# A change to a kernel

A Trainium2 kernel in Tile for eight cores. Each change is traced through the code before it is run; then its result is given, and at the end why.

## The inputs

From the reference program:

~~~python
kernel_name = 'mk_seq_postln_d2_jaxref_r4_6b682e'
~~~

The reference program's inputs, by name, type and shape, before any split over the cores:

~~~text
L0_attn_x: bfloat16 [8, 1024, 256]
L0_attn_qkv_weight: bfloat16 [768, 256]
L0_attn_proj_weight: bfloat16 [256, 256]
L0_attn_proj_bias: bfloat16 [256]
L0_ffn_router_w: bfloat16 [8, 256]
L0_ffn_router_b: bfloat16 [8]
L0_ffn_experts_inter: bfloat16 [7, 256, 1024]
L0_ffn_experts_out: bfloat16 [7, 1024, 256]
L1_attn_W_q: bfloat16 [256, 256]
L1_attn_W_k: bfloat16 [256, 256]
L1_attn_W_v: bfloat16 [256, 256]
L1_attn_b_q: bfloat16 [256]
L1_attn_b_k: bfloat16 [256]
L1_attn_b_v: bfloat16 [256]
L1_ffn_gate: bfloat16 [8, 256]
L1_ffn_corr_bias: bfloat16 [8]
L1_ffn_w1: bfloat16 [8, 128, 128]
L1_ffn_w2: bfloat16 [8, 128, 128]
L1_ffn_fc1_w: bfloat16 [128, 256]
L1_ffn_fc2_w: bfloat16 [256, 128]
L1_ffn_up_w: bfloat16 [1024, 256]
L1_ffn_down_w: bfloat16 [256, 1024]
~~~

## The kernel

This version passes the check below. Parts that the changes do not touch are left out, as marked.

~~~python
from contextlib import ExitStack
import numpy as np
import ml_dtypes
import concourse.bass as bass
from concourse import mybir
from concourse.kernels.custom_comms.mesh import tile_mesh_allgather_device, tile_mesh_alltoall_device
from concourse.replica_groups import get_cc_xor_peer_info
GROUPS = [list(range(8))]
F = mybir.ActivationFunctionType
A = mybir.AluOpType
X = mybir.AxisListType.X
F32, BF, F16 = mybir.dt.float32, mybir.dt.bfloat16, mybir.dt.float16
U32 = mybir.dt.uint32
E = mybir.EngineType
CH = ((0, 4), (4, 2), (6, 1), (7, 1))
S = 160
NS = 7 * S
NK = (NS + 127) // 128
CAP = 1024.0
def input_shard_spec():
    return {}
def _consts():
    eye = np.eye(128)
    tri = np.triu(np.ones((128, 128)), 1)
    ones = np.ones((128, 128))
    blk = np.kron(np.eye(16), np.ones((8, 8)))
    blk16 = np.kron(np.eye(16), np.ones((8, 1)))
    iota = np.tile(np.arange(S)[None, :], (128, 1))
    slot = np.full((128, NK), -5.0)
    for k in range(NK):
        for p in range(128):
            s = k * 128 + p
            if s < NS:
                slot[p, k] = s % S
# ... lines 35 to 41 stand in the diff
    nc = tc.nc
    c16n, cbn, c32n, ltn = _consts()
    c16d, cbd, c32d, ltd = (nc.inline_tensor(a, name=n) for a, n in ((c16n, "k16"), (cbn, "kbf"), (c32n, "k32"), (ltn, "klt")))
    out = outs[0]
    with (
        tc.sbuf_pool(name="sb", bufs=1) as sb,
        tc.sbuf_pool(name="wk", bufs=2) as wk,
        ExitStack() as late,
        tc.tile_pool(name="dr", bufs=1, space=bass.MemoryType.DRAM) as dr,
        tc.manual_schedule(engines={E.SP}),
    ):
        moe, att, psA = ExitStack(), ExitStack(), ExitStack()
# ... lines 54 to 64 stand in the diff
                nc.scalar.activation(o, i, func)
            elif func == F.Relu:
                nc.vector.tensor_scalar(o, i, 0.0, None, op0=A.max)
            else:
                nc.vector.tensor_copy(o, i)
        def evac(o, i, func=F.Copy):
            cnt[0] += 1
            ev("a" if cnt[0] % 2 else "v", o, i, func)
        c16 = sb.tile([128, c16n.shape[1]], F16, name="c16")
        cb = sb.tile([128, cbn.shape[1]], BF, name="cb")
        c32 = sb.tile([128, c32n.shape[1]], F32, name="c32")
        lt = sb.tile([128, 8], F32, name="lt")
        eye16, tri16, ones16, iota16 = (c16[:, a:b] for a, b in ((0, 128), (128, 256), (256, 384), (384, 384 + S)))
        eyeb, onesb = cb[:, 0:128], cb[:, 128:256]
# ... lines 79 to 84 stand in the diff
        nc.scalar.dma_start(out=qkvw[:, 2:6], in_=qsrc[:, 2:6])
        nc.sync.dma_start(out=cb[:], in_=cbd[:, :])
        nc.scalar.preload_act_table_set("natural_log_exp_and_others")
        pid = nc.sync.partition_id()
        xb = ap.tile([128, 8, 256], BF, name="xb")
        xsrc = x[bass.ds(pid, 1)].rearrange("o (p t) c -> p (o t) c", t=8)
        for h in range(2):
            nc.sync.dma_start(out=xb[:, 4 * h : 4 * h + 4], in_=xsrc[:, 4 * h : 4 * h + 4])
        xi = sb.tile([128, 8, 256], BF, name="xi")
        xis = x.rearrange("b (j r) c -> j r b c", r=8)[:, bass.ds(pid, 1)].rearrange("j o b c -> j (o b) c")
        nc.scalar.dma_start(out=qkvw[:, 0:2], in_=qsrc[:, 0:2])
        for h in range(2):
            nc.sync.dma_start(out=xi[:, 4 * h : 4 * h + 4], in_=xis[:, 4 * h : 4 * h + 4])
        nc.sync.dma_start(out=c32[:], in_=c32d[:, :])
        nc.sync.dma_start(out=c16[:], in_=c16d[:, :])
        nc.sync.dma_start(out=lt[:], in_=ltd[bass.ds(pid, 1), :].to_broadcast([128, 8]))
        def load(name, shape, src, pool=None):
            t = (pool or sb).tile(shape, BF, name=name)
            nc.sync.dma_start(out=t[:], in_=src[:] if not isinstance(src, bass.AP) else src)
            return t
        projw = load("projw", [128, 2, 256], ins["L0_attn_proj_weight"].rearrange("(a p) c -> p a c", p=128))
        pb = load("pb", [1, 256], ins["L0_attn_proj_bias"].rearrange("(o c) -> o c", o=1))
        rw = load("rw", [8, 256], ins["L0_ffn_router_w"])
        rb = load("rb", [1, 8], ins["L0_ffn_router_b"].rearrange("(o c) -> o c", o=1))
        wi, wo = [], []
        def load_expert(e):
            wi.append(load(f"wi{e}", [128, 2, 1024], ins["L0_ffn_experts_inter"][e].rearrange("(a p) i -> p a i", p=128), mp))
            wo.append(load(f"wo{e}", [128, 8, 256], ins["L0_ffn_experts_out"][e].rearrange("(a p) c -> p a c", p=128), mp))
        load_expert(0)
        def transposes(dst3, blocks, ident, dt, eng=None):
            P = blocks[0].shape[0]
            t = tr16(dt)
            v = t[:, 0 : len(blocks) * P].rearrange("p (n q) -> p n q", q=P)
            for n, b in enumerate(blocks):
                nc.tensor.transpose(v[:, n, :], b, ident)
            (evac if eng is None else (lambda o, i: ev(eng, o, i)))(dst3, v)
        wqkvT = ap.tile([128, 2, 6, 128], BF, name="wqkvT")
        xbT = ap.tile([128, 2, 8, 128], BF, name="xbT")
        xiT = ap.tile([128, 2, 8, 128], BF, name="xiT")
        for c in range(2):
            transposes(wqkvT[:, c, 2:6], [qkvw[:, a, c * 128 : c * 128 + 128] for a in range(2, 6)], eyeb, BF)
# ... lines 126 to 131 left out
        vkp = [mm512() for i in range(2)]
# ... lines 133 to 135 left out
        for t in range(8):
            p = mm512()
            for c in range(2):
                nc.tensor.matmul(p[:], lhsT=xbT[:, c, t], rhs=wqkvT[:, c, 2:6].rearrange("p a q -> p (a q)"), start=(c == 0), stop=(c == 1))
            ev("av"[t % 2], kk[:, t], p[:, 0:256], F.Relu)
            ev("av"[t % 2], vv[:, t, :, 0:128], p[:, 256:512].rearrange("p (i q) -> p i q", i=2), F.Relu)
# ... lines 142 to 146 left out
        for i in range(2):
            vm = wk.tile([128, 128], F32, name="vm")
            nc.vector.scalar_tensor_tensor(vm[:], vkp[i][:, 0:128], 1.0 / 1024, blk, op0=A.mult, op1=A.mult)
            nc.vector.reduce_sum(pay[:, i, 0:8], vm[:].rearrange("p (h e) -> p e h", e=8), axis=X)
            nc.vector.tensor_scalar(pay[:, i, 8:9], vkp[i][:, 128:129], 1.0 / 1024, None, op0=A.mult)
        vka = ap.tile([128, 16, 9], F32, name="vka")
        tile_mesh_allgather_device(tc, vka[:].rearrange("p (r i) f -> p r (i f)", r=8), pay[:].rearrange("p i f -> p (i f)"), "R p f -> S p R f", replica_groups=GROUPS)
# ... lines 154 to 169 left out
        bv = load("bv", [128, 256], ins["L1_attn_b_v"].rearrange("(o c) -> o c", o=1).to_broadcast([128, 256]))
        cbias = load("cbias", [128, 8], ins["L1_ffn_corr_bias"].rearrange("(o c) -> o c", o=1).to_broadcast([128, 8]))
# ... lines 172 to 177 left out
        for h in range(2):
            for i in range(2):
                p = mm512()
                for c in range(2):
                    nc.tensor.matmul(p[:], lhsT=wqkvT[:, c, i], rhs=xiT[:, c, 4 * h : 4 * h + 4].rearrange("p a q -> p (a q)"), start=(c == 0), stop=(c == 1))
                ev("a", qT[:, i, 4 * h : 4 * h + 4].rearrange("p a q -> p (a q)"), p[:], F.Relu)
# ... lines 184 to 189 left out
        blk_h = blk16.unsqueeze(1).to_broadcast([128, 16, 16])
        nc.gpsimd.tensor_tensor(vkx[:, :, 128:144], blk_h, vka[:, :, 8:9].to_broadcast([128, 16, 16]), op=A.mult)
        for h in range(4):
            r = slice(4 * h, 4 * h + 4)
            nc.vector.tensor_tensor(
                vkx[:, r, 0:128].rearrange("p r (h e) -> p r h e", e=8),
                vka[:, r, 0:8].unsqueeze(2).to_broadcast([128, 4, 16, 8]),
                blk16.unsqueeze(1).unsqueeze(3).to_broadcast([128, 4, 16, 8]),
                op=A.mult,
# ... lines 199 to 202 left out
        for b in range(8):
            p = mm512()
# ... lines 205 to 207 left out
            nc.scalar.activation(lnd[:, b].rearrange("p (i n) -> p i n", i=2), pv[:, :, 128:144], F.Ln, bias=epsd)
            nc.scalar.activation(rec[:, b], lnd[:, b], F.Exp, scale=-1.0)
            nc.vector.tensor_tensor(
                pi[:, b].rearrange("p (i h e) -> p i h e", i=2, e=8),
                pv[:, :, 0:128].rearrange("p i (h e) -> p i h e", e=8),
                rec[:, b].rearrange("p (i h) -> p i h", i=2).unsqueeze(3).to_broadcast([128, 2, 16, 8]),
                op=A.mult,
            )
        def ln_stats(src, mv):
            st = wk.tile([128, 6], F32, name="st", bufs=4)
            nc.vector.bn_stats(st[:], src)
            nc.vector.bn_aggr(mv, st[:])
        def ln_fin(mv, n):
            l = wk.tile([128, 8], F32, name="lnl", bufs=4)
            nc.scalar.activation(l[:, 0:n], mv[:, :, 1], F.Ln, bias=epsc)
            nc.scalar.activation(mv[:, :, 1], l[:, 0:n], F.Exp, scale=-0.5)
            nc.vector.scalar_tensor_tensor(mv[:, :, 0], mv[:, :, 0], -1.0, mv[:, :, 1], op0=A.mult, op1=A.mult)
        def ln_apply(eng, dst, src, mv):
            if eng == "a":
                nc.scalar.activation(dst, src, F.Identity, bias=mv[:, 0:1], scale=mv[:, 1:2])
            else:
                nc.vector.tensor_scalar(dst, src, mv[:, 1:2], mv[:, 0:1], op0=A.mult, op1=A.add)
# ... lines 230 to 232 left out
        for h in range(2):
            for c in range(2):
                transposes(piT[:, c, 4 * h : 4 * h + 4], [pi[:, b, c * 128 : c * 128 + 128] for b in range(4 * h, 4 * h + 4)], eye16, F16, "av"[c])
        for g in range(4):
            pp = []
            for b in (2 * g, 2 * g + 1):
                p = mm512()
# ... lines 240 to 246 left out
            for b, p in pp:
                ln_apply("a", x1[:, b], p[:, 0:256], mv1[:, b])
        att.close()
        gp = moe.enter_context(tc.sbuf_pool(name="gp", bufs=1, reuse_waits="tile"))
        x1T = gp.tile([128, 2, 8, 128], F16, name="x1T")
        lgp = mm512()
        for h in range(2):
            for c in range(2):
                transposes(x1T[:, c, 4 * h : 4 * h + 4], [x1[:, b, c * 128 : c * 128 + 128] for b in range(4 * h, 4 * h + 4)], eye16, F16, "av"[c])
# ... lines 256 to 264 left out
        M = sb.tile([128, 2, 256], F16, name="M")
        u = sb.tile([128, 2], F32, name="u")
        def prep_M():
            for a in range(2):
                p = mm512()
                for c in range(2):
                    nc.tensor.matmul(p[:, 0:256], lhsT=wqT[:, c, a], rhs=wkT[:, c].rearrange("p a q -> p (a q)"), start=(c == 0), stop=(c == 1))
                nc.scalar.activation(M[:, a], p[:, 0:256], F.Copy, scale=1.0 / 16)
                p = mm512()
                for c in range(2):
                    nc.tensor.matmul(p[:, 0:1], lhsT=wkT[:, c, a], rhs=bq[:, c : c + 1], start=(c == 0), stop=(c == 1))
                nc.scalar.activation(u[:, a : a + 1], p[:, 0:1], F.Copy, scale=1.0 / 16)
        gateT = sb.tile([128, 2, 8], BF, name="gateT")
        w1T = sb.tile([128, 8, 128], BF, name="w1T")
        w2T = sb.tile([128, 8, 128], BF, name="w2T")
# ... lines 280 to 282 left out
        downT = sb.tile([128, 8, 2, 128], BF, name="downT")
        fills = [
# ... lines 285 to 287 left out
            lambda: transposes(gateT[:], [gate[:, c * 128 : c * 128 + 128] for c in range(2)], eyeb[0:8, 0:8], BF, "a"),
# ... lines 289 to 298 left out
        ix8 = sb.tile([128, 8, 8], U32, name="ix8")
        for b in range(8):
            nc.vector.max(v8[:, b], lg[:, b])
        B88 = [128, 8, 8]
        sh = sb.tile(B88, F32, name="sh")
        nc.vector.tensor_tensor(sh[:], lg[:], v8[:, :, 0:1].to_broadcast(B88), op=A.subtract)
        ex = sb.tile(B88, F32, name="ex")
        nc.scalar.activation(ex[:], sh[:], F.Exp)
        for b in range(8):
            nc.vector.max_index(ix8[:, b], v8[:, b], lg[:, b])
        fill(6)
        ixf = sb.tile([128, 8, 2], F32, name="ixf")
        nc.vector.tensor_copy(ixf[:], ix8[:, :, 0:2])
        i8b = i8c.unsqueeze(1).to_broadcast(B88)
        m0 = sb.tile(B88, F32, name="m0")
        nc.vector.tensor_tensor(m0[:], i8b, ixf[:, :, 0:1].to_broadcast(B88), op=A.is_equal)
        m1 = sb.tile(B88, F32, name="m1")
        nc.vector.tensor_tensor(m1[:], i8b, ixf[:, :, 1:2].to_broadcast(B88), op=A.is_equal)
        nc.vector.tensor_tensor(m0[:], m0[:], m1[:], op=A.add)
        sm = sb.tile([128, 8], F32, name="sm")
        nc.vector.reduce_sum(sm[:], ex[:], axis=X)
        rs = sb.tile([128, 8], F32, name="rs")
        nc.vector.reciprocal(rs[:], sm[:])
        nc.vector.tensor_tensor(m0[:], m0[:], ex[:], op=A.mult)
        ws = sb.tile(B88, F32, name="ws")
        nc.vector.tensor_tensor(ws[:], m0[:], rs[:].unsqueeze(2).to_broadcast(B88), op=A.mult)
        mk = sb.tile(B88, F16, name="mk")
        nc.vector.tensor_scalar(mk[:], ws[:], 0.0, None, op0=A.is_gt)
        mka = sb.tile([128, 8, 64], F16, name="mka")
        tile_mesh_allgather_device(tc, mka[:], mk[:].rearrange("p a b -> p (a b)"), "R p f -> S p R f", replica_groups=GROUPS)
        def prefix(p, m3, extra):
            nc.tensor.matmul(p[:, 0:64], lhsT=tri16, rhs=m3.rearrange("p a b -> p (a b)"), start=True, stop=False)
            for b in range(7):
                nc.tensor.matmul(
                    p[:, 8 * (b + 1) : 64], lhsT=ones16, rhs=m3[:, b : b + 1].to_broadcast([128, 7 - b, 8]), start=False, stop=(b == 6 and extra is None)
                )
            if extra is not None:
                nc.tensor.matmul(p[:, 0:64], lhsT=eye16, rhs=extra.rearrange("p a b -> p (a b)"), start=False, stop=True)
        lrp = mm512()
        prefix(lrp, mk[:], None)
        lr = sb.tile(B88, F32, name="lr")
        lrp3 = lrp[:, 0:64].rearrange("p (a b) -> p a b", b=8)
        nc.vector.scalar_tensor_tensor(lr[:], lrp3, 1.0, mk[:], op0=A.add, op1=A.mult)
        nc.vector.tensor_scalar(lr[:], lr[:], -1.0, None, op0=A.add)
        nw = sb.tile([128, 8], F32, name="nw")
        G = gp.tile([128, 8, NS], F16, name="G")
# ... lines 345 to 351 stand in the diff
            p = mm512()
            for c in range(2):
# ... lines 354 to 362 stand in the diff
        mkl = sb.tile([128, 8, 64], F16, name="mkl")
        def positions():
            nc.vector.tensor_tensor(mkl[:], mka[:], lt[:].unsqueeze(2).to_broadcast([128, 8, 64]), op=A.mult)
            with nc.allow_low_precision("counts up to 8 are exact"):
                nc.vector.reduce_sum(msum[:].rearrange("p a b -> p (a b)"), mka[:].rearrange("p r f -> p f r"), axis=X)
                nc.vector.reduce_sum(msl[:].rearrange("p a b -> p (a b)"), mkl[:].rearrange("p r f -> p f r"), axis=X)
            posp = mm512()
            prefix(posp, msum[:], msl[:])
            kp = sb.tile(B88, F32, name="kp")
            nc.vector.scalar_tensor_tensor(kp[:], posp[:, 0:64].rearrange("p (a b) -> p a b", b=8), CAP, mk[:], op0=A.is_lt, op1=A.mult)
            lrk = sb.tile(B88, F16, name="lrk")
            nc.vector.scalar_tensor_tensor(kp[:], lr[:], 1.0, kp[:], op0=A.add, op1=A.mult)
            nc.vector.tensor_scalar(lrk[:], kp[:], -1.0, None, op0=A.add)
            nc.vector.tensor_scalar(nw[:], ws[:, :, 7], 1.0, None, op0=A.add)
            tp = tr16(F16)
            nc.tensor.transpose(tp[0:64, 0:128], lrk[:].rearrange("p a b -> p (a b)"), eye16)
            lrT = sb.tile([64, 128], F16, name="lrT")
            nc.vector.tensor_copy(lrT[:], tp[0:64, 0:128])
            lrd = dr.tile([8, 8, 128], F16, name="lrd")
            nc.sync.dma_start(out=lrd[:].rearrange("e b j -> b e j"), in_=lrT[:])
            nc.gpsimd.memset(GT[:, NK - 1], -1.0)
            for e in range(7):
                s = e * S
                while s < e * S + S:
                    k, p0 = divmod(s, 128)
                    n = min(128 - p0, e * S + S - s)
                    nc.sync.dma_start(out=GT[p0 : p0 + n, k], in_=lrd[e].rearrange("b j -> (b j)").unsqueeze(0).to_broadcast([n, 1024]))
                    s += n
        GT = gp.tile([128, NK, 1024], F16, name="GT")
        oT = gp.tile([128, 2, NK * 128], F16, name="oT")
        nc.gpsimd.memset(oT[:, :, NS:], 0.0)
        og = gp.tile([128, NK, 2, 128], F16, name="og")
        hTs = {}
        def exp_up(e):
            hT = wk.tile([128, 8, S], F16, name="hT", bufs=3)
            for n_, g in enumerate(((0, 1, 2), (3, 4, 5), (6, 7))):
                p = mm512()
# ... lines 400 to 419 stand in the diff
            exp_up(e)
            exp_down(e - 1)
            if e >= 4:
                for k in (3 * e - 12, 3 * e - 11, 3 * e - 10):
                    nc.vector.tensor_scalar(GT[:, k], GT[:, k], slotc[:, k : k + 1], None, op0=A.is_equal)
            if e == 5:
                ogt(0, 4)
        exp_down(6)
        ogt(4, 7)
        ogt(7, 9)
        x2 = sb.tile([128, 8, 256], F16, name="x2")
        mv2 = sb.tile([128, 8, 2], F32, name="mv2")
        def ln_group(h, rr, mv, dst):
            ln_fin(mv[:, 2 * h : 2 * h + 2], 2)
            for b, r in rr:
                ln_apply("a", dst[:, b], r, mv[:, b])
        prev = None
        for g in range(4):
            rr = []
            for b in (2 * g, 2 * g + 1):
                p = mm512()
                for k in range(NK):
                    nc.tensor.matmul(p[:, 0:256], lhsT=GT[:, k, b * 128 : b * 128 + 128], rhs=og[:, k].rearrange("p c q -> p (c q)"), start=(k == 0), stop=(k == NK - 1))
                r = wk.tile([128, 256], F32, name="r", bufs=4)
                nc.vector.scalar_tensor_tensor(r[:], x1[:, b], nw[:, b : b + 1], p[:, 0:256], op0=A.mult, op1=A.add)
                ln_stats(r[:], mv2[:, b])
                rr.append((b, r[:]))
            if prev:
                ln_group(*prev)
            prev = (g, rr, mv2, x2)
        ln_group(*prev)
        xa = sb.tile([128, 8, 256], F16, name="xa")
        tile_mesh_alltoall_device(tc, xa[:], x2[:], replica_groups=GROUPS)
        for f in (
            lambda: transposes(w1T[:], [w1[:, e] for e in range(8)], eyeb, BF, "v"),
            lambda: transposes(w2T[:], [w2[:, e] for e in range(8)], eyeb, BF, "v"),
            lambda: transposes(downT[:, 0:4].rearrange("p k a q -> p (k a) q"), [down[:, a, k * 128 : k * 128 + 128] for k in range(4) for a in range(2)], eyeb, BF, "v"),
            lambda: transposes(downT[:, 4:8].rearrange("p k a q -> p (k a) q"), [down[:, a, k * 128 : k * 128 + 128] for k in range(4, 8) for a in range(2)], eyeb, BF, "v"),
        ):
            f()
# ... lines 460 to 488 stand in the diff
        V = fp.tile([128, 8, 256], F16, name="V")
        x3 = fp.tile([128, 8, 256], F16, name="x3")
        x3T = fp.tile([128, 2, 8, 128], F16, name="x3T")
        mv3 = sb.tile([128, 8, 2], F32, name="mv3")
        st3 = {}
        def att_S(t):
            p = big()
            for h in range(2):
                for c in range(2):
# ... lines 498 to 504 stand in the diff
        def att_T(t):
# ... lines 506 to 512 stand in the diff
            st3[t] = [PT, rsum]
        def att_V(t):
            PT, rsum = st3[t]
            rinv = wk.tile([128, 1], F32, name="rinv", bufs=4)
            nc.vector.reciprocal(rinv[:], rsum[:])
            p = mm512()
            for k in range(8):
                nc.tensor.matmul(p[:, 0:256], lhsT=PT[:, k], rhs=V[:, k], start=(k == 0), stop=(k == 7))
            r = wk.tile([128, 256], F32, name="r", bufs=4)
            nc.vector.scalar_tensor_tensor(r[:], p[:, 0:256], rinv[:], xav[:, t], op0=A.mult, op1=A.add)
            ln_stats(r[:], mv3[:, t])
            st3[t] = r
        def att_L(t):
            l = wk.tile([128, 1], F32, name="l3", bufs=4)
            nc.scalar.activation(l[:], mv3[:, t, 1:2], F.Ln, bias=epsc)
            nc.scalar.activation(l[:], l[:], F.Exp, scale=-0.5)
# ... lines 529 to 668 stand in the diff
            for arm in tc.SwitchCoreId([E.Pool], n=128):
                r = arm.logical % 8
# ... lines 671 to 695 stand in the diff
~~~

## The check

Each version is built for the chip and then run in the instruction-level simulator with its race detector on. The run must end, and the outputs must be finite and agree with the reference within bounds. A version can fail by a data race, a semaphore race, a deadlock, NaN or inf, wrong values, a read of memory that it has not written, or a refusal by the build. The simulator fills memory that was never written with NaN and refuses most reads of bytes that still belong to an earlier tile. Tile gives a tile its slot at its first write; tiles of one tag take their slots in the order in which the code first writes them, while other ready work may be reordered; a deadlock over slots is found when the kernel is built.

## Change 1, to the kernel above

~~~diff
--- before.py
+++ after.py
@@ -35,7 +35,7 @@
     i8 = np.tile(np.arange(8)[None, :], (128, 1))
     c16 = np.concatenate([eye, tri, ones, iota], 1).astype(np.float16)
     cb = np.concatenate([eye, ones], 1).astype(ml_dtypes.bfloat16)
-    c32 = np.concatenate([blk, blk16, slot, i8, np.full((128, 1), 1e-5), np.full((128, 1), 1e-15 / 1024)], 1).astype(np.float32)
+    c32 = np.concatenate([blk, blk16, slot, i8, np.full((128, 1), 1e-5), np.full((128, 1), 1e-15 / 1024), np.ones((128, 1))], 1).astype(np.float32)
     lt = (np.arange(8)[None, :] < np.arange(8)[:, None]).astype(np.float32)
     return c16, cb, c32, lt
 def kernel(tc, ins, outs):
@@ -54,11 +54,11 @@
         mp = moe.enter_context(tc.sbuf_pool(name="mp", bufs=1))
         ap = att.enter_context(tc.sbuf_pool(name="ap", bufs=1))
         ps = [psA.enter_context(tc.psum_pool(name="psA", bufs=1))]
-        nmm = [6]
+        nmm = [8]
         def mm512():
             return ps[0].tile([128, 512], F32, name="mm", bufs=nmm[0])
         def tr16(dt):
-            return ps[0].tile([128, 1024], dt, name="tr", bufs=2)
+            return mm512()[:].bitcast(dt)
         cnt = [0]
         def ev(eng, o, i, func=F.Copy):
             if eng == "a":
@@ -79,6 +79,7 @@
         blk, blk16, slotc, i8c = (c32[:, a:b] for a, b in ((0, 128), (128, 144), (144, 144 + NK), (144 + NK, 152 + NK)))
         epsc = c32[:, 152 + NK : 153 + NK]
         epsd = c32[:, 153 + NK : 154 + NK]
+        onec = c32[:, 154 + NK : 155 + NK]
         x = ins["L0_attn_x"]
         qkvw = ap.tile([128, 6, 256], BF, name="qkvw")
         qsrc = ins["L0_attn_qkv_weight"].rearrange("(a p) c -> p a c", p=128)
@@ -345,7 +346,7 @@
         xgT = gp.tile([128, 2, NS], F16, name="xgT")
         def build_G(e):
             for b in range(8):
-                (nc.gpsimd if b % 4 == 3 else nc.vector).tensor_scalar(
+                nc.vector.tensor_scalar(
                     G[:, b, e * S : e * S + S], iota16, lr[:, b, e : e + 1], ws[:, b, e : e + 1], op0=A.is_equal, op1=A.mult
                 )
         def gather(e):
@@ -354,9 +355,9 @@
                 for b in range(8):
                     nc.tensor.matmul(p[:, c * S : c * S + S], lhsT=x1[:, b, c * 128 : c * 128 + 128], rhs=G[:, b, e * S : e * S + S], start=(b == 0), stop=(b == 7))
             ev("a", xgT[:, :, e * S : e * S + S], p[:, 0 : 2 * S].rearrange("p (c s) -> p c s", c=2))
-        for e in range(3):
-            build_G(e)
+        build_G(0)
         gather(0)
+        build_G(1)
         gather(1)
         msum = sb.tile(B88, F16, name="msum")
         msl = sb.tile(B88, F16, name="msl")
@@ -400,20 +401,22 @@
                 for n, i in enumerate(g):
                     for c in range(2):
                         nc.tensor.matmul(p[:, n * S : n * S + S], lhsT=wi[e][:, c, i * 128 : i * 128 + 128], rhs=xgT[:, c, e * S : e * S + S], start=(c == 0), stop=(c == 1))
-                ev("vaa"[n_], hT[:, g[0] : g[-1] + 1].rearrange("p a s -> p (a s)"), p[:, 0 : len(g) * S], F.Relu)
+                ev("a", hT[:, g[0] : g[-1] + 1].rearrange("p a s -> p (a s)"), p[:, 0 : len(g) * S], F.Relu)
             hTs[e] = hT
         def exp_down(e):
             p = mm512()
             for c in range(2):
                 for i in range(8):
                     nc.tensor.matmul(p[:, c * S : c * S + S], lhsT=wo[e][:, i, c * 128 : c * 128 + 128], rhs=hTs[e][:, i], start=(i == 0), stop=(i == 7))
-            ev("v", oT[:, :, e * S : e * S + S], p[:, 0 : 2 * S].rearrange("p (c s) -> p c s", c=2))
+            ev("a", oT[:, :, e * S : e * S + S], p[:, 0 : 2 * S].rearrange("p (c s) -> p c s", c=2))
         def ogt(k0, k1):
             transposes(og[:, k0:k1].rearrange("p k c q -> p (k c) q"), [oT[:, c, k * 128 : k * 128 + 128] for k in range(k0, k1) for c in range(2)], eye16, F16)
         exp_up(0)
-        positions()
+        build_G(2)
         gather(2)
         for e in range(1, 7):
+            if e == 1:
+                positions()
             if e + 2 < 7:
                 build_G(e + 2)
                 gather(e + 2)
@@ -460,29 +463,30 @@
         moe.close()
         psA.close()
         fp = late.enter_context(tc.sbuf_pool(name="fp", bufs=1, reuse_waits="tile"))
-        psB = ExitStack()
+        psB = late
         ps[0] = psB.enter_context(tc.psum_pool(name="psB", bufs=1, reuse_waits="tile"))
         every = [fp.tile([128, 7, n, 256], BF, name=f"every{g}") for g, (t0, n) in enumerate(CH)]
         for g in range(len(CH)):
             nc.gpsimd.memset(every[g][:], 0.0)
-        nmm[0] = 2
+        nmm[0] = 4
         xaT = fp.tile([128, 2, 8, 128], F16, name="xaT")
-        for c in range(2):
-            transposes(xaT[:, c], [xa[:, t, c * 128 : c * 128 + 128] for t in range(8)], eye16, F16)
+        for h in range(2):
+            for c in range(2):
+                transposes(xaT[:, c, 4 * h : 4 * h + 4], [xa[:, t, c * 128 : c * 128 + 128] for t in range(4 * h, 4 * h + 4)], eye16, F16, "av"[c])
         def half(t3, c, h):
             return t3[:, c, 4 * h : 4 * h + 4].rearrange("p a q -> p (a q)")
         def big():
             return ps[0].tile([128, 1024], F32, name="S", bufs=2)
         gT = fp.tile([128, 2, 8, 128], F16, name="gT")
-        for a in range(2):
-            p = big()
-            for h in range(2):
-                for c in range(2):
-                    nc.tensor.matmul(p[:, h * 512 : h * 512 + 512], lhsT=M[:, c, a * 128 : a * 128 + 128], rhs=half(xaT, c, h), start=(c == 0), stop=(c == 1))
-            if a:
-                nc.vector.tensor_scalar(gT[:, a].rearrange("p a q -> p (a q)"), p[:], u[:, a : a + 1], None, op0=A.add)
-            else:
-                nc.scalar.activation(gT[:, a].rearrange("p a q -> p (a q)"), p[:], F.Identity, bias=u[:, a : a + 1])
+        def make_g(h):
+            for a in range(2):
+                p = mm512()
+                for c in range(2):
+                    nc.tensor.matmul(p[:], lhsT=M[:, c, a * 128 : a * 128 + 128], rhs=half(xaT, c, h), start=(c == 0), stop=(c == 1))
+                if a:
+                    nc.vector.tensor_scalar(half(gT, a, h), p[:], u[:, a : a + 1], None, op0=A.add)
+                else:
+                    nc.scalar.activation(half(gT, a, h), p[:], F.Identity, bias=u[:, a : a + 1])
         xav = fp.tile([128, 8, 256], F32, name="xav")
         for t in range(8):
             nc.gpsimd.tensor_tensor(xav[:, t], xa[:, t], bv[:], op=A.add)
@@ -498,7 +502,7 @@
                     nc.tensor.matmul(p[:, h * 512 : h * 512 + 512], lhsT=gT[:, c, t], rhs=half(xaT, c, h), start=(c == 0), stop=(c == 1))
             mx = wk.tile([128, 1], F32, name="mx", bufs=4)
             nc.vector.reduce_max(mx[:], p[:], axis=X, negate=True)
-            P = fp.tile([128, 8, 128], F16, name="P", bufs=2)
+            P = fp.tile([128, 8, 128], F16, name="P", bufs=3)
             rsum = wk.tile([128, 1], F32, name="rsum", bufs=4)
             nc.scalar.activation(P[:].rearrange("p a q -> p (a q)"), p[:], F.Exp, bias=mx[:], accum_out=rsum[:])
             st3[t] = [P, rsum]
@@ -506,7 +510,7 @@
             P, rsum = st3[t]
             PT = fp.tile([128, 8, 128], F16, name="PT", bufs=2)
             tt = tr16(F16)
-            v = tt[:].rearrange("p (n q) -> p n q", q=128)
+            v = tt.rearrange("p (n q) -> p n q", q=128)
             for k in range(8):
                 nc.tensor.transpose(v[:, k], P[:, k], eye16)
             ev("a", PT[:], v)
@@ -529,140 +533,142 @@
             nc.gpsimd.tensor_scalar(x3[:, t], st3[t][:], mv3[:, t, 0:1], l[:], op0=A.subtract, op1=A.mult)
         def att_X(t):
             transposes(x3T[:, :, t], [x3[:, t, c * 128 : c * 128 + 128] for c in range(2)], eye16, F16, "v")
-        att_S(0)
-        for t in range(0, 8, 2):
+        def make_V(t):
             p = mm512()
             for k in range(2):
                 for c in range(2):
                     nc.tensor.matmul(p[:, k * 256 : k * 256 + 256], lhsT=xaT[:, c, t + k], rhs=wv[:, c], start=(c == 0), stop=(c == 1))
             ev("a", V[:, t : t + 2].rearrange("p a q -> p (a q)"), p[:])
-        with tc.manual_schedule(engines={E.PE, E.Activation, E.DVE, E.Pool}):
-            for t in range(1, 12):
-                if t < 8:
-                    att_S(t)
-                if 0 <= t - 3 < 8:
-                    att_L(t - 3)
-                if t - 1 < 8:
-                    att_T(t - 1)
-                if 0 <= t - 2 < 8:
-                    att_V(t - 2)
-                if 0 <= t - 4 < 8:
-                    att_X(t - 4)
-        p = mm512()
-        for t in range(8):
-            for c in range(2):
-                nc.tensor.matmul(p[:, t * 8 : t * 8 + 8], lhsT=x3T[:, c, t], rhs=gateT[:, c], start=(c == 0), stop=(c == 1))
-        gl = p[:, 0:64]
-        B64 = [128, 64]
-        B16 = [128, 16, 4]
-        e1 = sb.tile(B64, F32, name="e1")
-        nc.vector.tensor_scalar(e1[:], gl, 0.0, None, op0=A.min)
-        nc.scalar.activation(e1[:], e1[:], F.Exp)
-        e2 = sb.tile(B64, F32, name="e2")
-        nc.scalar.activation(e2[:], gl, F.Abs)
-        nc.scalar.activation(e2[:], e2[:], F.Exp, scale=-1.0)
-        nc.vector.tensor_scalar(e2[:], e2[:], 1.0, None, op0=A.add)
-        nc.vector.reciprocal(e2[:], e2[:])
-        sc = sb.tile(B64, F32, name="sc")
-        nc.vector.tensor_tensor(sc[:], e1[:], e2[:], op=A.mult)
-        sf = sb.tile(B88, F32, name="sf")
-        nc.vector.tensor_tensor(sf[:], sc[:].rearrange("p (a b) -> p a b", b=8), cbias[:].unsqueeze(1).to_broadcast(B88), op=A.add)
-        sg = sf[:].rearrange("p a (g k) -> p (a g) k", k=4)
-        hi = sb.tile([128, 16, 2], F32, name="hi")
-        lo = sb.tile([128, 16, 2], F32, name="lo")
-        nc.vector.tensor_tensor(hi[:], sg[:, :, 0:2], sg[:, :, 2:4], op=A.max)
-        nc.vector.tensor_tensor(lo[:], sg[:, :, 0:2], sg[:, :, 2:4], op=A.min)
-        t1 = sb.tile([128, 16], F32, name="t1")
-        t2 = sb.tile([128, 16], F32, name="t2")
-        t3 = sb.tile([128, 16], F32, name="t3")
-        nc.vector.tensor_tensor(t1[:], hi[:, :, 0], hi[:, :, 1], op=A.max)
-        nc.vector.tensor_tensor(t2[:], hi[:, :, 0], hi[:, :, 1], op=A.min)
-        nc.vector.tensor_tensor(t3[:], lo[:, :, 0], lo[:, :, 1], op=A.max)
-        nc.vector.tensor_tensor(t2[:], t2[:], t3[:], op=A.max)
-        nc.vector.tensor_tensor(t1[:], t1[:], t2[:], op=A.add)
-        gs = t1[:].rearrange("p (a g) -> p a g", g=2)
-        gm = sb.tile([128, 8, 2], F32, name="gm")
-        nc.vector.tensor_tensor(gm[:, :, 0], gs[:, :, 0], gs[:, :, 1], op=A.is_ge)
-        nc.vector.tensor_scalar(gm[:, :, 1], gm[:, :, 0], -1.0, 1.0, op0=A.mult, op1=A.add)
-        nc.vector.tensor_tensor(sg, sg, gm[:].rearrange("p a g -> p (a g)").unsqueeze(2).to_broadcast(B16), op=A.mult)
-        v8b = sb.tile(B88, F32, name="v8b")
-        ix8b = sb.tile(B88, U32, name="ix8b")
-        for t in range(8):
-            nc.vector.max(v8b[:, t], sf[:, t])
-            nc.vector.max_index(ix8b[:, t], v8b[:, t], sf[:, t])
-        ixg = sb.tile([128, 8, 2], F32, name="ixg")
-        nc.vector.tensor_copy(ixg[:], ix8b[:, :, 0:2])
-        g0 = sb.tile(B88, F32, name="g0")
-        g1 = sb.tile(B88, F32, name="g1")
-        nc.vector.tensor_tensor(g0[:], i8b, ixg[:, :, 0:1].to_broadcast(B88), op=A.is_equal)
-        nc.vector.tensor_tensor(g1[:], i8b, ixg[:, :, 1:2].to_broadcast(B88), op=A.is_equal)
-        nc.vector.tensor_tensor(g0[:], g0[:], g1[:], op=A.add)
-        nc.vector.tensor_tensor(g0[:], g0[:], sc[:].rearrange("p (a b) -> p a b", b=8), op=A.mult)
-        gsum = sb.tile([128, 8], F32, name="gsum")
-        nc.vector.reduce_sum(gsum[:], g0[:], axis=X)
-        nc.vector.tensor_scalar(gsum[:], gsum[:], 1e-20, None, op0=A.add)
-        nc.vector.reciprocal(gsum[:], gsum[:])
-        wd = sb.tile(B88, F16, name="wd")
-        nc.vector.tensor_tensor(wd[:], g0[:], gsum[:].unsqueeze(2).to_broadcast(B88), op=A.mult)
-        tp = tr16(F16)
-        nc.tensor.transpose(tp[0:64, 0:128], wd[:].rearrange("p a b -> p (a b)"), eye16)
-        wdT = sb.tile([64, 128], F16, name="wdT")
-        nc.vector.tensor_copy(wdT[:], tp[0:64, 0:128])
-        wdd = dr.tile([8, 8, 128], F16, name="wdd")
-        nc.sync.dma_start(out=wdd[:].rearrange("e b j -> b e j"), in_=wdT[:])
         wdB = fp.tile([128, 8, 1024], F16, name="wdB")
-        for h in range(2):
-            nc.sync.dma_start(out=wdB[:, :, h * 512 : h * 512 + 512], in_=wdd[:, 4 * h : 4 * h + 4].rearrange("e b j -> e (b j)").unsqueeze(0).to_broadcast([128, 8, 512]))
-        psB.close()
-        ps[0] = late.enter_context(tc.psum_pool(name="psC", bufs=1, reuse_waits="tile"))
-        nmm[0] = 4
+        def gate_half(h, eng):
+            B4 = [128, 4, 8]
+            def tile_(n, shape, dt=F32):
+                return wk.tile(shape, dt, name=n, bufs=2)
+            p = mm512()
+            for t in range(4):
+                for c in range(2):
+                    nc.tensor.matmul(p[:, t * 8 : t * 8 + 8], lhsT=x3T[:, c, 4 * h + t], rhs=gateT[:, c], start=(c == 0), stop=(c == 1))
+            gl = tile_("gl", [128, 32])
+            nc.scalar.activation(gl[:], p[:, 0:32], F.Copy)
+            e1 = tile_("e1", [128, 32])
+            eng.tensor_scalar(e1[:], gl[:], 0.0, None, op0=A.min)
+            e2 = tile_("e2", [128, 32])
+            nc.scalar.activation(e2[:], gl[:], F.Abs)
+            nc.scalar.activation(e2[:], e2[:], F.Exp, scale=-1.0)
+            nc.scalar.activation(e1[:], e1[:], F.Exp)
+            nc.scalar.activation(e2[:], e2[:], F.Ln, bias=onec)
+            nc.scalar.activation(e2[:], e2[:], F.Exp, scale=-1.0)
+            sc = tile_("sc", B4)
+            eng.tensor_tensor(sc[:].rearrange("p a b -> p (a b)"), e1[:], e2[:], op=A.mult)
+            sf = tile_("sf", B4)
+            eng.tensor_tensor(sf[:], sc[:], cbias[:].unsqueeze(1).to_broadcast(B4), op=A.add)
+            sg = sf[:].rearrange("p a (g k) -> p (a g) k", k=4)
+            hi = tile_("hi", [128, 8, 2])
+            lo = tile_("lo", [128, 8, 2])
+            eng.tensor_tensor(hi[:], sg[:, :, 0:2], sg[:, :, 2:4], op=A.max)
+            eng.tensor_tensor(lo[:], sg[:, :, 0:2], sg[:, :, 2:4], op=A.min)
+            t1 = tile_("t1", [128, 8])
+            t2 = tile_("t2", [128, 8])
+            t3 = tile_("t3", [128, 8])
+            eng.tensor_tensor(t2[:], hi[:, :, 0], hi[:, :, 1], op=A.min)
+            eng.tensor_tensor(t3[:], lo[:, :, 0], lo[:, :, 1], op=A.max)
+            eng.tensor_tensor(t1[:], hi[:, :, 0], hi[:, :, 1], op=A.max)
+            eng.tensor_tensor(t2[:], t2[:], t3[:], op=A.max)
+            eng.tensor_tensor(t1[:], t1[:], t2[:], op=A.add)
+            gs = t1[:].rearrange("p (a g) -> p a g", g=2)
+            gm = tile_("gm", [128, 4, 2])
+            eng.tensor_tensor(gm[:, :, 0], gs[:, :, 0], gs[:, :, 1], op=A.is_ge)
+            eng.tensor_tensor(gm[:, :, 1], gs[:, :, 0], gs[:, :, 1], op=A.is_lt)
+            eng.tensor_tensor(sg, sg, gm[:].rearrange("p a g -> p (a g)").unsqueeze(2).to_broadcast([128, 8, 4]), op=A.mult)
+            v8b = tile_("v8b", B4)
+            ix8b = tile_("ix8b", B4, U32)
+            for t in range(4):
+                nc.vector.max(v8b[:, t], sf[:, t])
+            for t in range(4):
+                nc.vector.max_index(ix8b[:, t], v8b[:, t], sf[:, t])
+            ixg = tile_("ixg", [128, 4, 2])
+            eng.tensor_copy(ixg[:], ix8b[:, :, 0:2])
+            i8b4 = i8c.unsqueeze(1).to_broadcast(B4)
+            g0 = tile_("g0", B4)
+            g1 = tile_("g1", B4)
+            eng.tensor_tensor(g0[:], i8b4, ixg[:, :, 0:1].to_broadcast(B4), op=A.is_equal)
+            eng.tensor_tensor(g1[:], i8b4, ixg[:, :, 1:2].to_broadcast(B4), op=A.is_equal)
+            eng.tensor_tensor(g0[:], g0[:], g1[:], op=A.add)
+            eng.tensor_tensor(g0[:], g0[:], sc[:], op=A.mult)
+            gsum = tile_("gsum", [128, 4])
+            nc.vector.reduce_sum(gsum[:], g0[:], axis=X)
+            nc.vector.tensor_scalar(gsum[:], gsum[:], 1e-20, None, op0=A.add)
+            nc.vector.reciprocal(gsum[:], gsum[:])
+            wd = tile_("wd", B4, F16)
+            eng.tensor_tensor(wd[:], g0[:], gsum[:].unsqueeze(2).to_broadcast(B4), op=A.mult)
+            return wd
+        def gate_bcast(h, wd):
+            tp = tr16(F16)
+            nc.tensor.transpose(tp[0:32, 0:128], wd[:].rearrange("p a b -> p (a b)"), eye16)
+            wdT = wk.tile([32, 128], F16, name="wdT")
+            nc.vector.tensor_copy(wdT[:], tp[0:32, 0:128])
+            wdd = dr.tile([8, 4, 128], F16, name=f"wdd{h}")
+            nc.sync.dma_start(out=wdd[:].rearrange("e b j -> b e j"), in_=wdT[:])
+            nc.sync.dma_start(out=wdB[:, :, h * 512 : h * 512 + 512], in_=wdd[:].rearrange("e b j -> e (b j)").unsqueeze(0).to_broadcast([128, 8, 512]))
         hs = fp.tile([128, 8, 1024], BF, name="hs")
         latT = sb.tile([128, 1024], F16, name="latT")
-        for h in range(2):
+        cT = sb.tile([128, 1024], BF, name="cT")
+        y = fp.tile([128, 8, 256], BF, name="y")
+        mv4 = sb.tile([128, 8, 2], F32, name="mv4")
+        acc, ras = [None, None], [None, None]
+        def lat(h):
             p = mm512()
             for c in range(2):
                 nc.tensor.matmul(p[:], lhsT=fc1T[:, c], rhs=half(x3T, c, h), start=(c == 0), stop=(c == 1))
             ev("a", latT[:, h * 512 : h * 512 + 512], p[:])
-        for h in range(2):
+        def shared_up(h):
             for s in range(8):
                 p = mm512()
                 for c in range(2):
                     nc.tensor.matmul(p[:], lhsT=upT[:, c, s], rhs=half(x3T, c, h), start=(c == 0), stop=(c == 1))
                 hv = hs[:, s, h * 512 : h * 512 + 512]
                 nc.scalar.activation(hv, p[:], F.Relu)
-                (nc.gpsimd if s % 4 == 0 else nc.vector).tensor_tensor(hv, hv, hv, op=A.mult)
-        acc = [ps[0].tile([128, 4, 256], F32, name="acc", bufs=2) for _ in range(2)]
-        cT = sb.tile([128, 1024], BF, name="cT")
-        rts = [fp.tile([128, 8, 512], BF, name=f"rt{h}") for h in range(2)]
-        y = fp.tile([128, 8, 256], BF, name="y")
-        mv4 = sb.tile([128, 8, 2], F32, name="mv4")
-        def shared_down(t):
-            for s in range(8):
-                nc.tensor.matmul(acc[t // 4][:, t % 4], lhsT=hs[:, s, t * 128 : t * 128 + 128], rhs=downT[:, s].rearrange("p a q -> p (a q)"), start=(s == 0 and t % 2 == 0), stop=False, skip_group_check=True)
-        def routed(h):
-            hs_ = slice(h * 512, h * 512 + 512)
+                nc.vector.tensor_tensor(hv, hv, hv, op=A.mult)
+        def shared_down(h):
+            acc[h] = ps[0].tile([128, 4, 256], F32, name="S", bufs=2)
+            for t in range(4 * h, 4 * h + 4):
+                for s in range(8):
+                    nc.tensor.matmul(acc[h][:, t % 4], lhsT=hs[:, s, t * 128 : t * 128 + 128], rhs=downT[:, s].rearrange("p a q -> p (a q)"), start=(s == 0 and t % 2 == 0), stop=False, skip_group_check=True)
+        def routed_up(h):
+            ras[h] = fp.tile([128, 8, 512], BF, name="ra", bufs=1)
+            rq = fp.tile([128, 8, 512], BF, name=f"rq{h}")
             for e in range(8):
                 p = mm512()
-                nc.tensor.matmul(p[:], lhsT=w1T[:, e], rhs=latT[:, hs_], start=True, stop=True)
-                a = fp.tile([128, 512], BF, name="ra", bufs=4)
-                nc.scalar.activation(a[:], p[:], F.Relu)
-                b2 = fp.tile([128, 512], BF, name="rc", bufs=4)
-                eng = nc.gpsimd if e % 4 == 3 else nc.vector
-                eng.tensor_tensor(b2[:], a[:], wdB[:, e, hs_], op=A.mult)
-                eng.tensor_tensor(rts[h][:, e], b2[:], a[:], op=A.mult)
-        def routed2(h):
-            hs_ = slice(h * 512, h * 512 + 512)
+                nc.tensor.matmul(p[:], lhsT=w1T[:, e], rhs=latT[:, h * 512 : h * 512 + 512], start=True, stop=True)
+                nc.scalar.activation(ras[h][:, e], p[:], F.Relu)
+                (nc.gpsimd if e % 4 == 3 else nc.vector).tensor_tensor(rq[:, e], ras[h][:, e], ras[h][:, e], op=A.mult)
+            ras[h] = rq
+        def routed_w(h):
+            for e in range(8):
+                nc.vector.tensor_tensor(ras[h][:, e], ras[h][:, e], wdB[:, e, h * 512 : h * 512 + 512], op=A.mult)
+        def routed_down(h):
             p = mm512()
             for n, e in enumerate((0, 1, 2, 4, 5, 6, 3, 7)):
-                nc.tensor.matmul(p[:], lhsT=w2T[:, e], rhs=rts[h][:, e], start=(n == 0), stop=(n == 7))
-            ev("a", cT[:, hs_], p[:])
-        def finish_tile(t):
+                nc.tensor.matmul(p[:], lhsT=w2T[:, e], rhs=ras[h][:, e], start=(n == 0), stop=(n == 7))
+            ev("a", cT[:, h * 512 : h * 512 + 512], p[:])
+        r4 = {}
+        def finish_a(t):
             nc.tensor.matmul(acc[t // 4][:, t % 4], lhsT=cT[:, t * 128 : t * 128 + 128], rhs=fc2T[:].rearrange("p a q -> p (a q)"), start=False, stop=True, skip_group_check=True)
             r = wk.tile([128, 256], F32, name="r", bufs=4)
             nc.vector.tensor_tensor(r[:], acc[t // 4][:, t % 4], x3[:, t], op=A.add)
             ln_stats(r[:], mv4[:, t])
+            r4[t] = r
+        def finish_b(t):
             ln_fin(mv4[:, t : t + 1], 1)
-            ln_apply("a", y[:, t], r[:], mv4[:, t])
+            ln_apply("a", y[:, t], r4[t][:], mv4[:, t])
+        def finish(ts):
+            prev = None
+            for t in ts:
+                finish_a(t)
+                if prev is not None:
+                    finish_b(prev)
+                prev = t
+            finish_b(prev)
         def send(g):
             t0, n = CH[g]
             recv = cc.sems[g]
@@ -671,25 +677,58 @@
                 if r:
                     to = get_cc_xor_peer_info(arm.logical, r, node_id_4=arm.node_id_4)
                     cc.remote_dma(every[g][:, r - 1], y[:, t0 : t0 + n], remote_sem=recv, pid=to.peer_pid, routing_id=to.peer_routing_id, dma_engine_mask=to.peer_dma_mask)
-                else:
-                    if g == 0:
-                        cc.wait_entry_barrier(synchronizes=[e[:] for e in every])
+                elif g == 0:
+                    cc.wait_entry_barrier(synchronizes=[e[:] for e in every])
+        def receive():
+            for arm in tc.SwitchCoreId([E.Pool], n=128):
+                if arm.logical % 8 == 0:
                     inc = sum(bin(get_cc_xor_peer_info(arm.logical + q, q, node_id_4=arm.node_id_4).peer_dma_mask).count("1") for q in range(1, 8))
-                    cc.wait_inc(recv, inc, acquire=[every[g][:]])
-            o = out.rearrange("b (j r) c -> j b r c", r=8)[:, :, t0 : t0 + n]
-            nc.sync.dma_start(out=o[:, 0], in_=y[:, t0 : t0 + n])
-            nc.sync.dma_start(out=o[:, 1:8], in_=every[g][:])
-        with tc.collective(replica_groups=GROUPS, shared_outs=[e[:] for e in every], sems=len(CH)) as cc:
-            for t in range(8):
-                shared_down(t)
-            routed(0)
-            routed(1)
-            routed2(0)
-            for t in range(4):
-                finish_tile(t)
+                    for g in range(len(CH)):
+                        cc.wait_inc(cc.sems[g], inc, acquire=[every[g][:]])
+            for g, (t0, n) in enumerate(CH):
+                o = out.rearrange("b (j r) c -> j b r c", r=8)[:, :, t0 : t0 + n]
+                nc.sync.dma_start(out=o[:, 0], in_=y[:, t0 : t0 + n])
+                nc.sync.dma_start(out=o[:, 1:8], in_=every[g][:])
+        with (
+            tc.manual_schedule(engines={E.PE, E.Activation, E.Pool}),
+            tc.collective(replica_groups=GROUPS, shared_outs=[e[:] for e in every], sems=len(CH)) as cc,
+        ):
+            make_g(0)
+            att_S(0)
+            make_g(1)
+            for t in range(1, 13):
+                if t < 8:
+                    att_S(t)
+                if t < 5:
+                    make_V(2 * t - 2)
+                if 0 <= t - 4 < 8:
+                    att_L(t - 4)
+                if 0 <= t - 2 < 8:
+                    att_T(t - 2)
+                if 0 <= t - 5 < 8:
+                    att_X(t - 5)
+                if 0 <= t - 3 < 8:
+                    att_V(t - 3)
+                if t == 9:
+                    wd0 = gate_half(0, nc.vector)
+                    lat(0)
+            shared_up(0)
+            gate_bcast(0, wd0)
+            wd1 = gate_half(1, nc.vector)
+            routed_up(0)
+            lat(1)
+            shared_down(0)
+            gate_bcast(1, wd1)
+            shared_up(1)
+            routed_w(0)
+            routed_down(0)
+            routed_up(1)
+            finish(range(0, 4))
             send(0)
-            routed2(1)
+            shared_down(1)
+            routed_w(1)
+            routed_down(1)
             for g in range(1, len(CH)):
-                for t in range(CH[g][0], CH[g][0] + CH[g][1]):
-                    finish_tile(t)
+                finish(range(CH[g][0], CH[g][0] + CH[g][1]))
                 send(g)
+            receive()
~~~

### Trace

1. The hunks in order.
   - `_consts`: one column of ones joins `c32`; `onec` names column 154+NK.
   - `psA`: tag `mm` goes from 6 to 8 buffers. Tag `tr` goes away, and `tr16` returns a bitcast `mm` tile.
   - `build_G`: all on VectorE. The first two experts are interleaved with `gather`.
   - Experts: evacuations move to ScalarE, `build_G(2)` precedes `gather(2)`, and `positions()` moves into trip e=1.
   - Tail: one PSUM pool `psB` with `mm` 4 and `S` 2; `xaT` and `gT` are made by halves. `P` gets 3 buffers, and `tt.rearrange` replaces `tt[:].rearrange`.
   - Gating, routed and shared work is rewritten per half (`gate_half`, `gate_bcast`, `routed_up`, and so on). `acc` uses tag `S`, and `ra` has one buffer.
   - The attention pipeline gets a new schedule: trips 1 to 12, with `make_V` inside the loop. The receives move to the end.

2. Constants. `c32` had 128+16+NK+8+2 = 154+NK columns, so the added one is index 154+NK. `onec = c32[:, 154 + NK : 155 + NK]` takes exactly it. The tile is sized from `c32n.shape[1]` and loaded whole, so the bias of `Ln` has a writer. This closes.

3. PSUM space. In `psA`, one `mm` tile is 512×4 = 2048 B, one bank; 8 buffers fill 8 banks, and `tr` is gone. In `psB`, 4 `mm` banks plus two `S` tiles of 4096 B (two banks each) are 4+4 = 8. The Trainium skill's PSUM page gives 8 banks of 2 KiB, so both fit. A bitcast tile has 1024 16-bit columns, and the widest printed transpose use is 8×128 = 1024, so it stays in one bank. The transposes write even, unit-step runs, which that page says land at their own addresses.

4. Front part. Does moving `positions()` read `GT` or `lr` early? `GT` is created before `exp_up(0)`, and `positions()` is called after. The broadcasts into `GT` come before the compare at e=4, which touches k=0,1,2. `gather(2)` now follows `build_G(2)`. For e=1, `build_G(3)` precedes `gather(3)`, and the last pair is expert 6 at e=4. `exp_up(1)` reads `xgT` for expert 1, gathered earlier. Nothing fails here.

5. `gT` by halves. `make_g(0)` writes `gT` tiles 0–3 for both a. `att_S(0)` reads `gT[:, c, 0]` and both halves of `xaT`, which the preceding transposes wrote. `make_g(1)` comes before `att_S(1)`, hence before `att_S(4)`, its first reader. This closes.

6. Buffers in the pipeline, trip t: `att_S(t)`, `make_V`, `att_L(t-4)`, `att_T(t-2)`, `att_X(t-5)`, `att_V(t-3)`.
   - `P`, 3 buffers: at `att_S(t)` tiles t-1 and t-2 are still unread, so three are live. `P` of t-3 was read in trip t-1.
   - `rsum`, 4 buffers: t, t-1, t-2 and t-3 are live. `rsum` of t-4 was read by `att_V(t-4)` in trip t-1.
   - `PT`, 2 buffers: `att_T(t-2)` is written while t-3 waits for `att_V`. Two are live.
   - `r`, 4 buffers: written in trip t-1, read by `att_L` in trip t.

   Every tile's last reader precedes in program order the write that needs its slot, so no cycle over slots appears.

7. `V`. Who writes each of its 8 row blocks before the first read? The writer is `ev("a", V[:, t : t + 2]...)` in `make_V(t)`, called by `if t < 5: make_V(2 * t - 2)`:
   - trip 1: `make_V(0)` writes V[:, 0:2]
   - trip 2: `make_V(2)` writes V[:, 2:4]
   - trip 3: `make_V(4)` writes V[:, 4:6]
   - trip 4: `make_V(6)` writes V[:, 6:8]

   The reader is `att_V`, with `for k in range(8): nc.tensor.matmul(p[:, 0:256], lhsT=PT[:, k], rhs=V[:, k], ...)`. It needs all eight blocks in every call. The call is `if 0 <= t - 3 < 8: att_V(t - 3)`, so trip 3 issues `att_V(0)`.

   In trip 3 the order is `att_S(3)`, `make_V(4)`, `att_T(1)`, `att_V(0)`. At that point V[:, 0:6] is written, while V[:, 6] and V[:, 7] are not. Their writer comes in trip 4.

8. Can anything rescue this read? A dependency from `make_V(6)` to `att_V(0)` would need the write to come first in the trace; here the read is traced first, so the write is ordered after the read. The schedule fixes PE and Activation to written order: `tc.manual_schedule(engines={E.PE, E.Activation, E.Pool})`. The projection matmuls of `make_V(6)` therefore follow those of `att_V(0)` on the PE queue, and its ScalarE copy waits for these projection matmuls. The removed code called all four V projections before the pipeline, and no other printed line writes `V`. `V` is a fresh tile of `fp`, opened after `moe.close()`, so its last two blocks hold either never-written bytes or bytes of an earlier tile. The read fails on every schedule. `att_V(1)` in trip 4 would be fine, since `make_V(6)` precedes it.

9. Gating. `gate_half(0)` in trip 9 reads `x3T` tiles 0–3; `att_X(3)` ran in trip 8. `gate_half(1)` follows the loop, where `att_X(7)` ran in trip 12. `gl` is copied from PSUM to SBUF by ScalarE before use. `sc` is exp(min(g,0)) times exp(-ln(1+exp(-|g|))), which is the sigmoid as before. Each tag has two buffers for two calls. Nothing fails.

10. Routed and shared parts. `ra`, one buffer: the second tile is first written in `routed_up(1)`, after the `rq` squares of half 0 are traced. `rq` then takes `wdB`, loaded by `gate_bcast` before `routed_w`. `acc[0]` and `acc[1]` take the two `S` slots after the last `att_S`, and no later `S` tile exists. In `shared_down` the start flag is set at even t only, one per bank: two 256-column groups share a bank, and the PSUM page describes this form (one `first_mm`, later groups overwrite on clear bits) over disjoint columns.

11. Space and receives. `P` adds 2 KiB. `ra` becomes one 8 KiB tile in place of four 1 KiB `ra` and four 1 KiB `rc` tiles. The gate tiles move from `sb` to `wk` at half size, twice. Net growth is small. The waits for all four groups sit in `receive()` before their output DMAs, and the sends keep one semaphore per group. Some lines around `collective` are left out; nothing printed contradicts this order.

12. Forecast. The only fault found is certain: in trip 3, `att_V(0)` reads V[:, 6:8] one trip before `make_V(6)` writes it. The slot counts and the bank sum give no earlier refusal or deadlock. The check should stop on a read of unwritten or foreign bytes. Showing up first as NaN is the lesser alternative.

Verdict before the run: it reads memory that it has not written, or goes out of bounds (chance of passing: 3 in 100).

### Result

The version read memory that it had not written, or went out of bounds.

~~~text
concourse.bass_interp.WorkerFailure: Worker process crashed during simulation: 1 (exit code 1), 2 (exit code 1), 3 (exit code 1), 4 (exit code 1), 5 (exit code 1), 6 (exit code 1), 7 (exit code 1), 8 (exit code 1)
Worker 1 raised RuntimeError: Attempt to read data for sbuf tensor V_1534 (id: 151) accessed memory that's potentially conflicting with
- wo5_304 (line 103, id: 49)
(The other workers' errors are in this exception's `raised`, and on stderr.)
~~~

## Trying a fix

Step 7 found this fault. The message names `V_1534` as the tensor read and `wo5_304`, id 49, as the earlier holder: the V[:, 6:8] of `att_V(0)` is unwritten. All four projections must precede it; starting them one trip sooner keeps the interleaving.

~~~diff
--- before.py
+++ after.py
@@ -697,9 +697,10 @@
             att_S(0)
             make_g(1)
+            make_V(0)
             for t in range(1, 13):
                 if t < 8:
                     att_S(t)
-                if t < 5:
-                    make_V(2 * t - 2)
+                if t < 4:
+                    make_V(2 * t)
                 if 0 <= t - 4 < 8:
                     att_L(t - 4)
~~~

`make_V(0)` now precedes the loop, and trips 1, 2 and 3 write blocks 2:4, 4:6 and 6:8. `make_V(6)` stands before `att_V(0)` in trip 3, so all eight blocks have writers. No tile is added; each projection borrows one of four `mm` slots, which its ScalarE copy frees. The build and slot allocation already passed with nearly this order. The remaining risk is a fault in the rewritten gating or the late receives, which the first run likely never reached. Chance of passing: 85 in 100.

The patched version passed the check.

The pass confirms the cause: with `make_V(6)` in trip 3, every block of `V` has its writer before `att_V(0)`. That cures the fault in this check; the patched version was not run on a chip. The projections stay in the pipeline, but `make_V(0)` leaves the loop and stands before `att_S(1)`. Issuing both `make_V(4)` and `make_V(6)` in trip 3 would also serve. The change's other hunks passed only together.

## Why change 1 failed

The deciding rule, that bytes of an earlier tile may not be read, is the simulator's; the missing write follows from the code. Before the change, the loop of projections stood in front of the pipeline's loop and protected these reads. A chip would be harmed too: the first tile's product would take two blocks of stale bytes as values (not run).

The trace in hindsight. Steps 7 and 8 decided it, and both hold. The result settles step 8's alternative, "never-written bytes or bytes of an earlier tile": it was an earlier tile, an expert weight. Step 6 stands: `P` of t-3 was read by `att_T(t-3)` and `rsum` of t-4 by `att_V(t-4)`, both in trip t-1, so its counts hold. Step 11 dismissed the space growth without a full total; the patched version shares that growth and passes. Step 11 is false in "Some lines around `collective` are left out": the kernel text and the diff together print every line of the tail from `moe.close()` on. The order of sends and receives that it gives is right, and the patched version shares it. Step 10's one-bank flag argument agrees with the patched version's pass.

To carry over. When a producer loop is folded into a software pipeline, list which trip writes each block and which trip first reads it. Each write must stand in front of that read, by its place inside the trip where both fall in one trip, as `make_V(6)` and `att_V(0)` do in the patch.
